# A change to a kernel

A Trainium2 kernel in Tile for eight cores. Each change is traced through the code before it is run; then its result is given, and at the end why.

## The reference

~~~python
import numpy as np
import jax
import jax.numpy as jnp
def _softmax(x, axis=-1):
    return jax.nn.softmax(x, axis=axis)
def _gelu(x):
    return jax.nn.gelu(x, approximate=True)
def _silu(x):
    return jax.nn.silu(x)
def _sigmoid(x):
    return jax.nn.sigmoid(x)
def _layernorm(x, axis=-1, eps=1e-05):
    m = jnp.mean(x, axis=axis, keepdims=True)
    v = jnp.var(x, axis=axis, keepdims=True)
    return (x - m) / jnp.sqrt(v + eps)
def _scatter_add(tgt, idx, src, axis=0):
    return tgt.at[idx].add(src)
def _segment_sum(src, seg, n):
    return jax.ops.segment_sum(src, seg, n)
kernel_name = 'mk_sandwich_d1_jaxref_r2_b403cd'
def setup_float32(seed: int=0):
    np.random.seed(seed)
    _w = jnp.asarray
    def _L0_attn_setup():
        import jax, jax.numpy as jnp
        import numpy as np
        H = 16
        W = 64
        NEG = -1000000000.0
        def _neighborhood(t, nb):
            tp = jnp.pad(t, ((0, 0), (W, W), (0, 0), (0, 0)))
            idx = jnp.arange(nb)[:, None] * W + jnp.arange(3 * W)[None, :]
            return tp[:, idx]
        key = jax.random.key(0)
        k0, k1, k2 = jax.random.split(key, 3)
        B, N, C = (2, 2048, 512)
        x = jax.random.normal(k0, (B, N, C), dtype=jnp.float32)
        w_qkv = jax.random.normal(k1, (C, 3 * C), dtype=jnp.float32) * 0.02
        w_out = jax.random.normal(k2, (C, C), dtype=jnp.float32) * 0.02
        b_out = jnp.zeros((C,), dtype=jnp.float32)
        return {'x': x, 'w_qkv': w_qkv, 'w_out': w_out, 'b_out': b_out}
    _L0_attn_in = _L0_attn_setup()
    def _L0_ffn_setup():
        import jax, jax.numpy as jnp
        import numpy as np
        B, N, D = (4, 1024, 512)
        SPARSITY = 0.01
        key = jax.random.key(0)
        k1, k2, k3 = jax.random.split(key, 3)
        x = jax.random.normal(k1, (B, N, D), dtype=jnp.float32)
        spatial = jax.random.normal(k2, (D, D), dtype=jnp.float32) * 0.02
        freq = jnp.fft.fft(spatial, axis=-1)
        k = int(D * SPARSITY)
        mag = jnp.abs(freq)
        kth = jax.lax.top_k(mag, k)[0][:, -1:]
        w_sparse = jnp.where(mag >= kth, freq, 0.0 + 0j)
        bias = jax.random.normal(k3, (D,), dtype=jnp.float32) * 0.01
        return {'x': x, 'w_freq_real': jnp.real(w_sparse).astype(jnp.float32), 'w_freq_imag': jnp.imag(w_sparse).astype(jnp.float32), 'bias': bias}
    _L0_ffn_in = _L0_ffn_setup()
    _d = {'L0_attn_x': _L0_attn_in['x'], 'L0_attn_w_qkv': _L0_attn_in['w_qkv'], 'L0_attn_w_out': _L0_attn_in['w_out'], 'L0_attn_b_out': _L0_attn_in['b_out'], 'L0_ffn_w_freq_real': _L0_ffn_in['w_freq_real'], 'L0_ffn_w_freq_imag': _L0_ffn_in['w_freq_imag'], 'L0_ffn_bias': _L0_ffn_in['bias']}
    _x0 = _d['L0_attn_x']
    _d['L0_attn_x'] = jax.random.normal(jax.random.fold_in(jax.random.key(0), 1), (2, 8192, 512), dtype=_x0.dtype)
    del _x0
    return _d
def reference_float32(L0_attn_x, L0_attn_w_qkv, L0_attn_w_out, L0_attn_b_out, L0_ffn_w_freq_real, L0_ffn_w_freq_imag, L0_ffn_bias):
    def _L0_attn_ref(x, w_qkv, w_out, b_out):
        import jax, jax.numpy as jnp
        import numpy as np
        H = 16
        W = 64
        NEG = -1000000000.0
        def _neighborhood(t, nb):
            tp = jnp.pad(t, ((0, 0), (W, W), (0, 0), (0, 0)))
            idx = jnp.arange(nb)[:, None] * W + jnp.arange(3 * W)[None, :]
            return tp[:, idx]
        B, N, C = x.shape
        Dh = C // H
        scale = Dh ** (-0.5)
        pad = W // 2
        nb = N // W
        qkv = (x @ w_qkv).reshape(B, N, 3, H, Dh)
        q, k, v = (qkv[:, :, 0], qkv[:, :, 1], qkv[:, :, 2])
        qb = q.reshape(B, nb, W, H, Dh)
        kn = _neighborhood(k, nb)
        vn = _neighborhood(v, nb)
        logits = jnp.einsum('bnqhd,bnkhd->bhnqk', qb, kn) * scale
        q_idx = jnp.arange(W)[:, None]
        k_idx = jnp.arange(3 * W)[None, :]
        rel = k_idx - W - q_idx
        win = (rel >= -pad) & (rel <= pad - 1)
        j_abs = jnp.arange(nb)[:, None, None] * W + (k_idx[None] - W)
        valid = win[None] & (j_abs >= 0) & (j_abs < N)
        logits = jnp.where(valid[None, None], logits, NEG)
        attn_local = jax.nn.softmax(logits, axis=-1)
        out_local = jnp.einsum('bhnqk,bnkhd->bnqhd', attn_local, vn).reshape(B, N, H, Dh)
        kg = k[:, ::W]
        vg = v[:, ::W]
        lg = jnp.einsum('bnhd,bghd->bhng', q, kg) * scale
        attn_g = jax.nn.softmax(lg, axis=-1)
        out_global = jnp.einsum('bhng,bghd->bnhd', attn_g, vg)
        out = (out_local + out_global).reshape(B, N, C)
        return out @ w_out + b_out
    def _L0_ffn_ref(x, w_freq_real, w_freq_imag, bias):
        import jax, jax.numpy as jnp
        import numpy as np
        B, N, D = (4, 1024, 512)
        SPARSITY = 0.01
        w = jax.lax.complex(w_freq_real, w_freq_imag)
        x_freq = jnp.fft.fft(x, axis=-1)
        y_freq = jnp.einsum('bnd,do->bno', x_freq, w)
        y = jnp.real(jnp.fft.ifft(y_freq, axis=-1))
        return y + bias
    x = L0_attn_x
    x = x + _layernorm(_L0_attn_ref(_layernorm(x, axis=-1), L0_attn_w_qkv, L0_attn_w_out, L0_attn_b_out), axis=-1)
    x = x + _layernorm(_L0_ffn_ref(_layernorm(x, axis=-1), L0_ffn_w_freq_real, L0_ffn_w_freq_imag, L0_ffn_bias), axis=-1)
    return x
_drawn_inputs = setup_float32
def setup_float32(seed=0):
    import zlib
    import numpy as np
    out = dict(_drawn_inputs(seed))
    spreads = {'L0_attn_b_out': (0.0, 0.1)}
    factors = {'L0_ffn_bias': 8.0}
    for name, (base, spread) in spreads.items():
        noise = np.random.default_rng([zlib.crc32(name.encode()), seed]).standard_normal(out[name].shape)
        drawn = base * np.exp(spread * noise) if base else spread * noise
        out[name] = jnp.asarray(drawn.astype(out[name].dtype))
    for name, factor in factors.items():
        out[name] = (out[name] * factor).astype(out[name].dtype)
    return out
def setup_inputs():
    return {k: jnp.asarray(v).astype(jnp.bfloat16) for k, v in setup_float32(0).items()}
def reference(**inputs):
    out = reference_float32(**{k: v.astype(jnp.float32) for k, v in inputs.items()})
    return jax.tree.map(lambda v: v.astype(jnp.bfloat16), out)
~~~

## The kernel

This version passes the check below.

~~~python
import math
import ml_dtypes
import numpy as np
import concourse.bass as bass
from concourse import mybir
F32 = mybir.dt.float32
BF16 = mybir.dt.bfloat16
ACT = mybir.ActivationFunctionType
ALU = mybir.AluOpType
NT = 2048
C = 512
H = 16
DH = 32
W = 64
EPS = 1e-5
SCALE = DH ** -0.5
def input_shard_spec():
    return {}
def _bf(a):
    return np.ascontiguousarray(np.asarray(a, np.float32)).astype(ml_dtypes.bfloat16)
def _constants(nc):
    n = np.arange(C)
    ang = 2.0 * np.pi * ((n[:, None] * n[None, :]) % C) / C
    cos, sin = np.cos(ang), np.sin(ang)
    cs = np.stack([cos.reshape(4, 128, C), (-sin).reshape(4, 128, C)], 0)
    cs = cs.transpose(2, 0, 1, 3)
    rows = []
    for r in range(8):
        cr, sr = cos[:, 64 * r:64 * r + 64], sin[:, 64 * r:64 * r + 64]
        a = np.concatenate([cr, -sr], 1).reshape(4, 128, 128)
        b = np.concatenate([sr, cr], 1).reshape(4, 128, 128)
        rows.append(np.stack([a, b], 0).transpose(2, 0, 1, 3))
    k, q = np.arange(128)[:, None], np.arange(64)[None, :]
    band = ((k - q >= 0) & (k - q <= 63)).astype(np.float32)
    edges = np.zeros((8, 128, 2, 64), np.float32)
    for r in range(8):
        first, last = band.copy(), band.copy()
        if r % 4 == 0:
            first[:32] = 0
        if r % 4 == 3:
            last[96:] = 0
        edges[r, :, 0], edges[r, :, 1] = first, last
    return dict(
        cs=nc.inline_tensor(_bf(cs), name="k_cs"),
        csr=nc.inline_tensor(_bf(np.stack(rows, 0)), name="k_csr"),
        band=nc.inline_tensor(_bf(band), name="k_band"),
        edges=nc.inline_tensor(_bf(edges), name="k_edges"),
        ident=nc.inline_tensor(_bf(np.eye(128)), name="k_ident"),
    )
def kernel(tc, ins, outs):
    nc = tc.nc
    con = _constants(nc)
    x = ins["L0_attn_x"][:, :, :].rearrange("b n c -> (b n) c")
    out = outs[0][:, :, :].rearrange("b n c -> (b n) c")
    groups = [list(range(8))]
    pid = nc.sync.partition_id()
    QN = 256
    NP = NT // QN
    on_dve = [False]
    def evac(out_ap, in_ap, act):
        if act and not on_dve[0]:
            nc.scalar.copy(out_ap, in_ap)
        else:
            nc.vector.tensor_copy(out_ap, in_ap)
    with (
        tc.sbuf_pool(name="const", bufs=1) as kp,
        tc.sbuf_pool(name="big", bufs=1) as big,
        tc.sbuf_pool(name="work", bufs=2) as wk,
        tc.sbuf_pool(name="ppool", bufs=2) as pp,
        tc.sbuf_pool(name="small", bufs=8) as sm,
        tc.tile_pool(name="dram", bufs=1, space=bass.MemoryType.DRAM) as dp,
        tc.psum_pool(name="ps_s", bufs=1) as ps_s,
        tc.psum_pool(name="ps_o", bufs=1) as ps_o,
        tc.psum_pool(name="ps_m", bufs=2) as ps_m,
    ):
        setup = tc.sbuf_pool(name="setup", bufs=1)
        su = setup.__enter__()
        row0 = pid * NT
        xs = {}
        def load_x(i, parts=1):
            t = wk.tile([128, 4, C], BF16, name="xin", bufs=2)
            n = 4 // parts
            for a in range(parts):
                nc.sync.dma_start(
                    out=t[:, n * a:n * a + n],
                    in_=x[bass.ds(row0 + 512 * i + 128 * n * a, 128 * n), :].rearrange("(t p) c -> p t c", p=128),
                )
            xs[i] = t
        wqkv = kp.tile([128, 4, 3 * C], BF16, name="wqkv")
        wv = ins["L0_attn_w_qkv"][:, :].rearrange("(k p) n -> p k n", p=128)
        ident = kp.tile([128, 128], BF16, name="ident")
        load_x(0, 4)
        xh = su.tile([64, C], BF16, name="xh")
        rl = 32 * ((pid * 511) // 8)
        rr = 32 * (((pid + 1) * 511 + 7) // 8)
        nc.sync.dma_start(out=xh[0:32, :], in_=x[bass.ds(rl, 32), :])
        nc.sync.dma_start(out=xh[32:64, :], in_=x[bass.ds(rr, 32), :])
        xg = su.tile([128, C], BF16, name="xg")
        xgv = x.rearrange("(g s) c -> g s c", s=W)
        nc.sync.dma_start(out=xg[:], in_=xgv[bass.ds((pid // 4) * 128, 128), 0, :])
        for a in (0, 2):
            nc.sync.dma_start(out=wqkv[:, :, C * a:C * a + C], in_=wv[:, :, C * a:C * a + C])
        nc.scalar.dma_start(out=ident[:], in_=con["ident"][:, :])
        nc.scalar.dma_start(out=wqkv[:, :, C:2 * C], in_=wv[:, :, C:2 * C])
        band = kp.tile([128, 64], BF16, name="band")
        nc.sync.dma_start(out=band[:], in_=con["band"][:, :])
        edges = kp.tile([128, 2, 64], BF16, name="edges")
        nc.sync.dma_start(out=edges[:], in_=con["edges"][bass.ds(pid, 1), :, :, :].rearrange("o p e q -> p (o e) q"))
        load_x(1, 2)
        csr = su.tile([128, 2, 4, 128], BF16, name="csr")
        nc.sync.dma_start(
            out=csr[:], in_=con["csr"][bass.ds(pid, 1), :, :, :, :].rearrange("o p a k n -> p (o a) k n")
        )
        wfr = su.tile([128, 2, 4, C], BF16, name="wfr")
        nc.sync.dma_start(
            out=wfr[:, 0], in_=ins["L0_ffn_w_freq_real"][:, :].rearrange("(k p) n -> p k n", p=128)
        )
        nc.sync.dma_start(
            out=wfr[:, 1], in_=ins["L0_ffn_w_freq_imag"][:, :].rearrange("(k p) n -> p k n", p=128)
        )
        cs = su.tile([128, 2, 4, C], BF16, name="cs")
        nc.sync.dma_start(out=cs[:], in_=con["cs"][:, :, :, :])
        wo_raw = su.tile([128, 4, C], BF16, name="wo_raw")
        nc.sync.dma_start(
            out=wo_raw[:], in_=ins["L0_attn_w_out"][:, :].rearrange("(k p) n -> p k n", p=128)
        )
        bo_raw = su.tile([128, C], BF16, name="bo_raw")
        nc.sync.dma_start(out=bo_raw[:], in_=ins["L0_attn_b_out"][None, :].to_broadcast([128, C]))
        bf_raw = su.tile([128, C], BF16, name="bf_raw")
        nc.sync.dma_start(out=bf_raw[:], in_=ins["L0_ffn_bias"][None, :].to_broadcast([128, C]))
        nhalf = kp.tile([128, 2], F32, name="nhalf")
        nc.gpsimd.memset(nhalf[:], -0.5)
        def rsqrt_eps(dst, src):
            n, w = src.shape[0], src.shape[1]
            nc.gpsimd.tensor_scalar(dst, src, EPS, None, op0=ALU.add)
            nc.gpsimd.tensor_tensor(dst, dst, nhalf[:n, :w], op=ALU.pow)
        warm = su.tile([128, 512], BF16, name="warm")
        masks = []
        def make_masks():
            for v in range(3):
                m = kp.tile([128, 4, 64], BF16, name=f"mask{v}")
                nc.vector.tensor_copy(m[:], band[:, None, :].to_broadcast([128, 4, 64]))
                if v == 0:
                    nc.vector.tensor_copy(m[:, 0], edges[:, 0])
                if v == 2:
                    nc.vector.tensor_copy(m[:, 3], edges[:, 1])
                masks.append(m)
        xc = big.tile([128, 16, C], BF16, name="xc")
        mv = big.tile([128, 16, 2], F32, name="mv")
        xnT = big.tile([128, 4, NT + 64], BF16, name="xnT")
        xgT = big.tile([128, 4, 128], BF16, name="xgT")
        xn_of = {}
        ln_rs, ln_mv = {}, {}
        def x_tile(key):
            return {"h": lambda: xh[:, :], "g": lambda: xg[:, :]}.get(key, lambda: xs[key // 4][:, key % 4])()
        def ln_stats(*keys):
            n = len(keys)
            rows = 64 if keys[0] == "h" else 128
            m = mv[:, keys[0]:keys[0] + n] if isinstance(keys[0], int) else sm.tile([128, 1, 2], F32, name="mvx")
            for a, key in enumerate(keys):
                st = sm.tile([128, 6], F32, name="st")
                nc.vector.bn_stats(st[:rows], x_tile(key))
                nc.vector.bn_aggr(m[:rows, a], st[:rows])
            rs = sm.tile([128, 2], F32, name="rs1")
            rsqrt_eps(rs[:rows, :n], m[:rows, :, 1])
            for a, key in enumerate(keys):
                ln_rs[key], ln_mv[key] = rs[:rows, a:a + 1], m[:rows, a, 0:1]
        def ln_apply(*keys):
            for key in keys:
                rs, m = ln_rs.pop(key), ln_mv.pop(key)
                xn = wk.tile([128, C], BF16, name="xn", bufs=4)
                rows = rs.shape[0]
                nc.vector.tensor_scalar(xn[:rows], x_tile(key), m, rs, op0=ALU.subtract, op1=ALU.mult)
                xn_of[key] = xn
        def ln_centre(*tiles):
            for i in tiles:
                nc.gpsimd.tensor_tensor(
                    xc[:, i], xs[i // 4][:, i % 4], mv[:, i, 0:1].to_broadcast([128, C]), op=ALU.subtract
                )
        def transposed(xn, rows):
            pt = ps_m.tile([128, 4, 128], BF16, name="mm")
            for k in range(4):
                nc.tensor.transpose(pt[:, k, :rows], xn[:rows, 128 * k:128 * k + 128], ident[:rows, :rows])
            return pt
        def ln_pe(i, act=True):
            pt = transposed(xn_of.pop(i), 128)
            evac(xnT[:, :, 32 + 128 * i:160 + 128 * i], pt[:], act)
        kT = big.tile([128, 4, NT + 64], BF16, name="kT")
        kgT = big.tile([128, 4, 128], BF16, name="kgT")
        v1 = big.tile([128, 17, H, DH + 1], BF16, name="v1")
        v2 = big.tile([128, 16, H, DH + 1], BF16, name="v2")
        vg = big.tile([128, H, DH + 1], BF16, name="vg")
        nc.gpsimd.memset(v1[:, :, :, DH:DH + 1], 1.0)
        nc.gpsimd.memset(vg[:, :, DH:DH + 1], 1.0)
        def proj_T(dst, src, col, act=True):
            n = dst.shape[-1]
            p = ps_m.tile([128, 512], F32, name="mm")
            for k in range(4):
                nc.tensor.matmul(
                    p[:, :n], lhsT=wqkv[:, k, col:col + 128], rhs=src[:, k, :], start=k == 0, stop=k == 3
                )
            evac(dst, p[:, :n], act)
        def proj_v(dst, src, rows, act=True):
            p = ps_m.tile([128, 512], F32, name="mm")
            for k in range(4):
                nc.tensor.matmul(
                    p[:rows], lhsT=src[:, k, :], rhs=wqkv[:, k, 2 * C:3 * C], start=k == 0, stop=k == 3
                )
            evac(dst, p[:rows].rearrange("p (h d) -> p h d", d=DH), act)
        qTs = {}
        def q_item(c, g, lo=0, hi=512):
            def fn():
                if c not in qTs:
                    qTs[c] = wk.tile([128, 4, 512], BF16, name="qT")
                proj_T(qTs[c][:, g, lo:hi], xnT[:, :, 512 * c + 32 + lo:512 * c + 32 + hi], 128 * g)
            return (1.05 * (hi - lo) / 512 + .05, fn)
        def k_item(lo, hi, g):
            def fn():
                proj_T(kT[:, g, lo:hi], xnT[:, :, lo:hi], C + 128 * g)
            return (1.05 * (hi - lo) / 512 + .05, fn)
        def kg_item(g):
            return (0.3, lambda: proj_T(kgT[:, g], xgT[:, :, :], C + 128 * g))
        def v_item(j):
            def fn():
                rows = 128 if j < 16 else 64
                proj_v(v1[:rows, j, :, 0:DH], xnT[:, :, 128 * j:128 * j + rows], rows)
            return (1.05, fn)
        def v2_item(p):
            def fn():
                lo, hi = 2 * p, 2 * p + 2
                nc.sync.dma_start(out=v2[0:64, lo:hi], in_=v1[64:128, lo:hi])
                nc.sync.dma_start(out=v2[64:128, lo:hi], in_=v1[0:64, lo + 1:hi + 1])
            return (0.0, fn)
        wo = kp.tile([128, 4, C], BF16, name="wo")
        bo = kp.tile([128, C], BF16, name="bo")
        bfb = kp.tile([128, C], BF16, name="bfb")
        def centered(dst, src):
            st = sm.tile([128, 6], F32, name="st")
            m = sm.tile([128, 2], F32, name="mvc")
            n = src.shape[0]
            nc.vector.bn_stats(st[:n], src)
            nc.vector.bn_aggr(m[:n], st[:n])
            nc.vector.tensor_scalar(dst, src, m[:n, 0:1], None, op0=ALU.subtract)
        ffm = kp.tile([128, 4, C], BF16, name="ffm")
        m_src = dp.tile([64, C], BF16, name="m_src")
        m_all = dp.tile([512, C], BF16, name="m_all")
        ab = su.tile([128, 4, 128], BF16, name="ab")
        def ab_item(o):
            def fn():
                p = ps_m.tile([128, 512], F32, name="mm")
                for a in range(2):
                    for k in range(4):
                        nc.tensor.matmul(
                            p[:, :128], lhsT=wfr[:, a, k, 128 * o:128 * o + 128], rhs=csr[:, a, k, :],
                            start=(a == 0 and k == 0), stop=(a == 1 and k == 3),
                        )
                nc.vector.tensor_scalar(ab[:, o], p[:, :128], 1.0 / C, None, op0=ALU.mult)
            return (0.6, fn)
        def m_fn():
            p = ps_m.tile([128, 512], F32, name="mm")
            for a in range(2):
                for o in range(4):
                    nc.tensor.matmul(
                        p[:64], lhsT=ab[:, o, 64 * a:64 * a + 64], rhs=cs[:, a, o, :],
                        start=(a == 0 and o == 0), stop=(a == 1 and o == 3),
                    )
            mr = su.tile([64, C], BF16, name="mr")
            centered(mr[:], p[:64])
            nc.sync.dma_start(out=m_src[:], in_=mr[:])
            with tc.collective(replica_groups=groups, shared_outs=[m_all[:]], sems=1) as cc:
                (recv,) = cc.sems
                inc = cc.remote_dma_broadcast_einops(
                    m_all[:].rearrange("a b -> (a b)"), m_src[:].rearrange("a b -> (a b)"),
                    remote_sem=recv, repeat="R c -> S (R c)",
                )
                cc.wait_inc(recv, inc, acquire=[m_all[:]])
            nc.sync.dma_start(out=ffm[:], in_=m_all[:].rearrange("(k p) n -> p k n", p=128))
        def weight_item(k):
            def fn():
                if k < 4:
                    centered(wo[:, k], wo_raw[:, k])
                else:
                    centered(bo[:], bo_raw[:])
                    centered(bfb[:], bf_raw[:])
            return (0.0, fn)
        onats, ps_of, o_of = {}, {}, {}
        def scores(u):
            p_, g = divmod(u, 4)
            q0 = QN * (p_ % 2)
            qT = qTs[p_ // 2]
            s = ps_s.tile([128, 4, 2, QN], F32, name="s")
            for b in range(4):
                for i in range(4):
                    k0 = QN * p_ + 64 * b
                    nc.tensor.matmul(
                        s[:, i, 0, 64 * b:64 * b + 64],
                        lhsT=kT[32 * i:32 * i + 32, g, k0:k0 + 128],
                        rhs=qT[32 * i:32 * i + 32, g, q0 + 64 * b:q0 + 64 * b + 64],
                        start=True, stop=True,
                    )
            for i in range(4):
                nc.tensor.matmul(
                    s[:, i, 1, :], lhsT=kgT[32 * i:32 * i + 32, g, :], rhs=qT[32 * i:32 * i + 32, g, q0:q0 + QN],
                    start=True, stop=True,
                )
            pl = pp.tile([128, 4, QN], BF16, name="pl")
            pg = pp.tile([128, 4, QN], BF16, name="pg")
            nc.scalar.activation(pl[:], s[:, :, 0, :], ACT.Exp, scale=SCALE)
            ps_of[u] = pl, pg
            return lambda: nc.scalar.activation(pg[:], s[:, :, 1, :], ACT.Exp, scale=SCALE)
        def mask(u):
            p_, pl = u // 4, ps_of[u][0]
            mk = masks[0 if p_ == 0 else 2 if p_ == NP - 1 else 1]
            nc.vector.tensor_tensor(
                pl[:].rearrange("p h (b q) -> p h b q", q=64),
                pl[:].rearrange("p h (b q) -> p h b q", q=64),
                mk[:, None, :, :].to_broadcast([128, 4, 4, 64]), op=ALU.mult,
            )
        def pv(u):
            p_, g = divmod(u, 4)
            pl, pg = ps_of.pop(u)
            if g == 0:
                onats[p_] = wk.tile([128, 2, H, DH], BF16, name="onat")
            o = ps_o.tile([128, 2, 512], F32, name="o")
            og = o[:, 1, 0:8 * (DH + 1)].rearrange("p (t h d) -> p t h d", t=2, d=DH + 1)
            ol = o[:, 0, 0:8 * (DH + 1)].rearrange("p (t h d) -> p t h d", t=2, d=DH + 1)
            for t in range(2):
                for i in range(4):
                    nc.tensor.matmul(
                        og[:, t, i, :], lhsT=pg[:, i, 128 * t:128 * t + 128], rhs=vg[:, 4 * g + i, :],
                        start=True, stop=True,
                    )
            for t in range(2):
                for i in range(4):
                    for e in range(2):
                        q0 = 128 * t + 64 * e
                        nc.tensor.matmul(
                            ol[64 * e:64 * e + 64, t, i, :], lhsT=pl[:, i, q0:q0 + 64],
                            rhs=(v1, v2)[e][:, 2 * p_ + t, 4 * g + i, :], start=True, stop=True,
                        )
            o_of[u] = o
        def normalise(u, add=None):
            p_, g = divmod(u, 4)
            o = o_of.pop(u)
            ov = o[:, :, 0:8 * (DH + 1)].rearrange("p k (a d) -> p k a d", d=DH + 1)
            r = sm.tile([128, 2, 8, 1], F32, name="r")
            nc.vector.reciprocal(r[:], ov[:, :, :, DH:DH + 1])
            on = wk.tile([128, 2, 8, DH], BF16, name="on")
            nc.vector.tensor_tensor(on[:], ov[:, :, :, 0:DH], r[:].to_broadcast([128, 2, 8, DH]), op=ALU.mult)
            (add or nc.gpsimd).tensor_tensor(
                onats[p_][:, :, 4 * g:4 * g + 4, :],
                on[:, 0].rearrange("p (t h) d -> p t h d", t=2),
                on[:, 1].rearrange("p (t h) d -> p t h d", t=2), op=ALU.add,
            )
        RC = C ** -0.5
        every, block = {}, []
        def open_block(p_):
            every.update({p_ + a: lp.tile([128, 8, 2 * C], BF16, name="every") for a in range(2)})
            block[:] = [tc.collective(
                replica_groups=groups, shared_outs=[every[p_][:], every[p_ + 1][:]], sems=4
            )]
            block.append(block[0].__enter__())
        class Tail:
            def __init__(self, p_, t0, n):
                self.p_, self.t0, self.n, self.i = p_, t0, n, 2 * p_ + t0
                self.xT = {}
            def pair(self, name):
                setattr(self, name, wk.tile([128, 2, C], BF16, name=name))
            def small(self, name):
                setattr(self, name, sm.tile([128, 2], F32, name=name))
            def y(self, a):
                t = self.t0 + a
                y = ps_m.tile([128, 512], F32, name="mm")
                for g in range(4):
                    nc.tensor.matmul(
                        y[:], lhsT=oTs[self.p_][:, g, 128 * t:128 * t + 128], rhs=wo[:, g, :],
                        start=g == 0, stop=g == 3,
                    )
                if a == 0:
                    self.pair("ysb")
                nc.vector.tensor_tensor(self.ysb[:, a], y[:], bo[:], op=ALU.add)
            def sumsq(self, src, acc):
                for a in range(self.n):
                    junk = wk.tile([128, C], BF16, name="junk")
                    nc.scalar.activation(
                        junk[:], getattr(self, src)[:, a], ACT.Square, scale=RC,
                        accum_out=getattr(self, acc)[:, a:a + 1],
                    )
            def y_sq(self):
                self.small("ss")
                self.sumsq("ysb", "ss")
            def y_rs(self):
                self.small("rsy")
                rsqrt_eps(self.rsy[:, :self.n], self.ss[:, :self.n])
            def x2(self):
                self.pair("x2c")
                for a in range(self.n):
                    nc.vector.scalar_tensor_tensor(
                        self.x2c[:, a], self.ysb[:, a], self.rsy[:, a:a + 1], xc[:, self.i + a],
                        op0=ALU.mult, op1=ALU.add,
                    )
            def x_sq(self):
                self.small("ss2")
                self.sumsq("x2c", "ss2")
            def x_rs(self):
                self.small("rs2")
                rsqrt_eps(self.rs2[:, :self.n], self.ss2[:, :self.n])
            def xm_(self):
                self.pair("xm")
                for a in range(self.n):
                    nc.gpsimd.tensor_tensor(
                        self.xm[:, a], self.x2c[:, a], mv[:, self.i + a, 0:1].to_broadcast([128, C]), op=ALU.add
                    )
            def xt(self, a):
                pt = transposed(self.x2c[:, a], 128)
                self.xT[a] = wk.tile([128, 4, 128], BF16, name="xT")
                evac(self.xT[a][:], pt[:], False)
            def u(self, a):
                u = ps_m.tile([128, 512], F32, name="mm")
                for k in range(4):
                    nc.tensor.matmul(u[:], lhsT=self.xT[a][:, k, :], rhs=ffm[:, k, :], start=k == 0, stop=k == 3)
                if a == 0:
                    self.pair("usb")
                nc.vector.scalar_tensor_tensor(
                    self.usb[:, a], u[:], self.rs2[:, a:a + 1], bfb[:], op0=ALU.mult, op1=ALU.add
                )
            def u_sq(self):
                self.small("ss3")
                self.sumsq("usb", "ss3")
            def u_rs(self):
                self.small("rz")
                rsqrt_eps(self.rz[:, :self.n], self.ss3[:, :self.n])
            def out(self):
                n, p_, i = self.n, self.p_, self.i
                mine = wk.tile([128, n, C], BF16, name=f"mine{n}", bufs=3 - n)
                for a in range(n):
                    nc.vector.scalar_tensor_tensor(
                        mine[:, a], self.usb[:, a], self.rz[:, a:a + 1], self.xm[:, a], op0=ALU.mult, op1=ALU.add
                    )
                o = C * self.t0
                cc = block[1]
                sem = cc.sems[i % 4]
                inc = cc.remote_dma_broadcast_einops(
                    every[p_][:, :, o:o + n * C], mine[:, :n].rearrange("p t c -> p (t c)"),
                    remote_sem=sem, repeat="R p f -> S p R f",
                )
                cc.wait_inc(sem, inc, acquire=[every[p_][:]])
                ov = out.rearrange("(r u p) c -> u p r c", r=8, p=128)
                for a in range(n):
                    nc.sync.dma_start(out=ov[i + a], in_=every[p_][:, :, o + C * a:o + C * a + C])
                if i % 4 + n == 4:
                    block[0].__exit__(None, None, None)
        oTs = {}
        def oT_fn(p_):
            oTs[p_] = wk.tile([128, 4, QN], BF16, name="oT")
            ov = onats[p_][:].rearrange("p t h d -> p t (h d)")
            pt = ps_m.tile([128, 4, QN], BF16, name="mm")
            for g in range(4):
                for t in range(2):
                    nc.tensor.transpose(
                        pt[:, g, 128 * t:128 * t + 128], ov[:, t, 128 * g:128 * g + 128], ident[:]
                    )
            evac(oTs[p_][:], pt[:], False)
        def ln_item(i):
            return (0.3, lambda: ln_pe(i), i)
        proj = []
        for g in range(1, 4):
            proj += [(g, k_item(0, 320, g)), (g, q_item(0, g, 0, 256)), (g, kg_item(g))]
        proj += [(4, ln_item(3)), (4, ln_item(4)), (4, v_item(3)), (4, v_item(4)), (4, v2_item(1))]
        for g in range(4):
            proj += [(4 + g, k_item(320, 576, g)), (4 + g, q_item(0, g, 256, 512))]
            proj += [(5 + g // 2, ab_item(g))]
        proj += [(7, (2.1, m_fn))]
        proj.sort(key=lambda e: e[0])
        for c in range(1, 4):
            s0 = 8 * c
            lo, hi = 512 * c + 64, 512 * c + 576
            t0 = 4 * c + 1
            last = [t0 + 2] if c == 3 else [t0 + 2, t0 + 3]
            proj += [(s0, ln_item(t0)), (s0, ln_item(t0 + 1))]
            proj += [(s0, v_item(t0)), (s0, v_item(t0 + 1)), (s0, v2_item(2 * c))]
            if c < 3:
                proj += [(s0, ln_item(i)) for i in last]
            mid = hi if c < 3 else lo + 256
            for g in range(4):
                proj += [(s0 + g, k_item(lo, mid, g)), (s0 + g, q_item(c, g, 0, 512 if c < 3 else 256))]
            if c == 3:
                proj += [(s0 + 4, ln_item(i)) for i in last]
            proj += [(s0 + 4, v_item(t0 + 2)), (s0 + 4, v_item(t0 + 3)), (s0 + 4, v2_item(2 * c + 1))]
            if c == 3:
                for g in range(4):
                    proj += [(s0 + 4 + g, k_item(mid, hi, g)), (s0 + 4 + g, q_item(c, g, 256, 512))]
        steps = 4 * NP
        pool, early, late, dve, act = ({s: [] for s in range(steps + 16)} for _ in range(5))
        for p_ in range(NP - 1):
            t, s = Tail(p_, 0, 2), 4 * p_ + 4
            short = p_ == NP - 2
            late[s + 1] += [(0.6, lambda p_=p_: oT_fn(p_))]
            early[s + 2] += [(1.05, lambda t=t: t.y(0)), (1.05, lambda t=t: t.y(1))]
            act[s + 2] += [t.y_sq]
            if short:
                act[s + 2] += [t.y_rs, t.x2, t.x_sq]
                pool[s + 3] += [t.x_rs, t.xm_]
                early[s + 3] += [(0.3, lambda t=t: t.xt(0)), (0.3, lambda t=t: t.xt(1))]
                late[s + 3] += [(1.05, lambda t=t: t.u(0)), (1.05, lambda t=t: t.u(1))]
                act[s + 3] += [t.u_sq, t.u_rs]
                continue
            pool[s + 3] += [t.y_rs]
            dve[s + 3] += [t.x2]
            act[s + 3] += [t.x_sq]
            pool[s + 4] += [t.x_rs, t.xm_]
            early[s + 4] += [(0.3, lambda t=t: t.xt(0)), (0.3, lambda t=t: t.xt(1))]
            early[s + 5] += [(1.05, lambda t=t: t.u(0)), (1.05, lambda t=t: t.u(1))]
            act[s + 5] += [t.u_sq]
            pool[s + 6] += [t.u_rs]
            dve[s + 6] += [t.out]
            if p_ % 2 == 0:
                pool[s + 6] += [lambda p_=p_: open_block(p_)]
        last_tail = t
        for k in range(5):
            dve[k + 1] += [lambda k=k: weight_item(k)[1]()]
        fixed = [sum(c for c, _ in early[s] + late[s]) for s in range(steps)]
        plan = {s: [] for s in range(steps)}
        ln_step = {}
        left = list(proj)
        for s in range(steps):
            rate = 0.0
            for d in range(s + 1, steps + 1):
                due = sum(it[0] for dl, it in left if dl <= d)
                rate = max(rate, (due + sum(fixed[s:d])) / (d - s))
            done = fixed[s]
            while left and (left[0][0] <= s + 1 or done + left[0][1][0] / 2 < rate):
                it = left.pop(0)[1]
                plan[s].append(it[:2])
                done += it[0]
                if len(it) == 3:
                    ln_step[it[2]] = s
        pairs = [(3, 4)] + [(i, i + 1) for i in range(5, 15, 2)] + [(15,)]
        for n, pair in enumerate(pairs):
            at = max(0, ln_step[pair[0]] - 3)
            if n >= 2:
                at = max(at, ln_step[pairs[n - 2][-1]])
            dve[at] += [lambda pair=pair: ln_stats(*pair)]
            dve[at + 1] += [lambda pair=pair: ln_apply(*pair)]
            pool[at + 2] += [lambda pair=pair: ln_centre(*pair)]
            if pair[-1] in (4, 8):
                pool[at + 2] += [lambda c=pair[-1] // 4 + 1: load_x(c)]
        E = mybir.EngineType
        late_pool, lp = tc.tile_pool(name="late", bufs=2, reuse_waits="tile"), None
        with tc.manual_schedule(engines={E.PE, E.Activation, E.DVE}):
            nc.vector.memset(warm[:], 0.0)
            pw = ps_m.tile([128, 512], F32, name="mm")
            for _ in range(14):
                nc.tensor.matmul(pw[:], lhsT=warm[:, 0:128], rhs=warm[:], start=True, stop=True)
            ln_stats(0)
            ln_stats(1)
            ln_apply(0)
            ln_pe(0, True)
            ln_stats(2)
            ln_apply(1)
            ln_pe(1, True)
            ln_stats("h")
            ln_apply(2)
            ln_pe(2, True)
            ln_stats("g")
            ln_apply("h")
            pt = transposed(xn_of.pop("h"), 64)
            nc.scalar.copy(xnT[:, :, 0:32], pt[:, :, 0:32])
            nc.scalar.copy(xnT[:, :, NT + 32:NT + 64], pt[:, :, 32:64])
            ln_apply("g")
            q_item(0, 0, 0, 256)[1]()
            make_masks()
            nc.vector.tensor_copy(xgT[:], transposed(xn_of.pop("g"), 128)[:])
            k_item(0, 320, 0)[1]()
            kg_item(0)[1]()
            ln_centre(0, 1, 2)
            for j in range(3):
                v_item(j)[1]()
            v2_item(0)[1]()
            proj_v(vg[:, :, 0:DH], xgT[:, :, :], 128, False)
            for s in range(steps):
                if s > 1:
                    normalise(s - 2)
                for fn in pool[s]:
                    fn()
                exp_g = scores(s)
                its = early[s] + plan[s] + late[s]
                acc, masked = 0.0, False
                for n, (cost, fn) in enumerate(its or [(0.0, lambda: None)]):
                    on_dve[0] = n == 0
                    fn()
                    acc += cost
                    on_dve[0] = False
                    if n == 0:
                        exp_g()
                    if not masked and (acc > 0.8 or n + 1 >= len(its)):
                        masked = True
                        mask(s)
                        for fn in dve[s]:
                            fn()
                for fn in act[s]:
                    fn()
                if s > 0:
                    pv(s - 1)
                if s == 8:
                    setup.__exit__(None, None, None)
                    lp = late_pool.__enter__()
            p_ = NP - 1
            ts = [Tail(p_, a, 1) for a in range(2)]
            normalise(steps - 2, nc.vector)
            pv(steps - 1)
            open_block(NP - 2)
            last_tail.out()
            oT = oTs[p_] = wk.tile([128, 4, QN], BF16, name="oT")
            ov = onats[p_][:].rearrange("p t h d -> p t (h d)")
            def o_transposed(gs):
                pt = ps_m.tile([128, 4, QN], BF16, name="mm")
                for g in gs:
                    for t in range(2):
                        nc.tensor.transpose(
                            pt[:, g, 128 * t:128 * t + 128], ov[:, t, 128 * g:128 * g + 128], ident[:]
                        )
                nc.vector.tensor_copy(oT[:, gs[0]:gs[-1] + 1], pt[:, gs[0]:gs[-1] + 1])
            o_transposed([0, 1, 2])
            normalise(steps - 1, nc.vector)
            yb = ps_s.tile([128, 4, 2, QN], F32, name="s")
            ys = [yb[:, a].rearrange("p k q -> p (k q)") for a in range(2)]
            for gs in ([0, 1, 2], [3]):
                if gs == [3]:
                    o_transposed(gs)
                for t in range(2):
                    for g in gs:
                        nc.tensor.matmul(
                            ys[t], lhsT=oT[:, g, 128 * t:128 * t + 128], rhs=wo[:, g, :],
                            start=g == 0, stop=g == 3,
                        )
            for t in range(2):
                ts[t].pair("ysb")
                nc.vector.tensor_tensor(ts[t].ysb[:, 0], ys[t], bo[:], op=ALU.add)
            for t in ts:
                t.y_sq()
                t.y_rs()
            for t in ts:
                t.x2()
            for t in ts:
                t.x_sq()
                t.x_rs()
            for t in ts:
                t.xt(0)
            for t in ts:
                t.xm_()
                t.u(0)
            for t in ts:
                t.u_sq()
                t.u_rs()
            for t in ts:
                t.out()
        late_pool.__exit__(None, None, None)
~~~

## The check

Each version is built for the chip and then run in the instruction-level simulator with its race detector on. The run must end, and the outputs must be finite and agree with the reference within bounds. A version can fail by a data race, a semaphore race, a deadlock, NaN or inf, wrong values, a read of memory that it has not written, or a refusal by the build. The simulator fills memory that was never written with NaN and refuses most reads of bytes that still belong to an earlier tile. Tile gives a tile its slot at its first write; tiles of one tag take their slots in the order in which the code first writes them, while other ready work may be reordered; a deadlock over slots is found when the kernel is built.

## Change 1, to the kernel above

~~~diff
--- before.py
+++ after.py
@@ -355,10 +355,8 @@
         RC = C ** -0.5
         every, block = {}, []
         def open_block(p_):
-            every.update({p_ + a: lp.tile([128, 8, 2 * C], BF16, name="every") for a in range(2)})
-            block[:] = [tc.collective(
-                replica_groups=groups, shared_outs=[every[p_][:], every[p_ + 1][:]], sems=4
-            )]
+            every[p_] = lp.tile([128, 8, 2 * C], BF16, name=f"every{p_ % 2}", bufs=1)
+            block[:] = [tc.collective(replica_groups=groups, shared_outs=[every[p_][:]], sems=2, stream=f"s{p_ % 2}")]
             block.append(block[0].__enter__())
         class Tail:
             def __init__(self, p_, t0, n):
@@ -439,7 +437,7 @@
                     )
                 o = C * self.t0
                 cc = block[1]
-                sem = cc.sems[i % 4]
+                sem = cc.sems[self.t0]
                 inc = cc.remote_dma_broadcast_einops(
                     every[p_][:, :, o:o + n * C], mine[:, :n].rearrange("p t c -> p (t c)"),
                     remote_sem=sem, repeat="R p f -> S p R f",
@@ -448,7 +446,7 @@
                 ov = out.rearrange("(r u p) c -> u p r c", r=8, p=128)
                 for a in range(n):
                     nc.sync.dma_start(out=ov[i + a], in_=every[p_][:, :, o + C * a:o + C * a + C])
-                if i % 4 + n == 4:
+                if self.t0 + n == 2:
                     block[0].__exit__(None, None, None)
         oTs = {}
         def oT_fn(p_):
@@ -499,11 +497,9 @@
             early[s + 2] += [(1.05, lambda t=t: t.y(0)), (1.05, lambda t=t: t.y(1))]
             act[s + 2] += [t.y_sq]
             if short:
-                act[s + 2] += [t.y_rs, t.x2, t.x_sq]
-                pool[s + 3] += [t.x_rs, t.xm_]
-                early[s + 3] += [(0.3, lambda t=t: t.xt(0)), (0.3, lambda t=t: t.xt(1))]
-                late[s + 3] += [(1.05, lambda t=t: t.u(0)), (1.05, lambda t=t: t.u(1))]
-                act[s + 3] += [t.u_sq, t.u_rs]
+                pool[s + 3] += [t.y_rs, lambda p_=p_: open_block(p_)]
+                dve[s + 3] += [t.x2]
+                act[s + 3] += [t.x_sq]
                 continue
             pool[s + 3] += [t.y_rs]
             dve[s + 3] += [t.x2]
@@ -514,8 +510,7 @@
             act[s + 5] += [t.u_sq]
             pool[s + 6] += [t.u_rs]
             dve[s + 6] += [t.out]
-            if p_ % 2 == 0:
-                pool[s + 6] += [lambda p_=p_: open_block(p_)]
+            pool[s + (5 if p_ == 0 else 3)] += [lambda p_=p_: open_block(p_)]
         last_tail = t
         for k in range(5):
             dve[k + 1] += [lambda k=k: weight_item(k)[1]()]
@@ -585,7 +580,7 @@
                     fn()
                 exp_g = scores(s)
                 its = early[s] + plan[s] + late[s]
-                acc, masked = 0.0, False
+                acc, masked = 0.0, 0
                 for n, (cost, fn) in enumerate(its or [(0.0, lambda: None)]):
                     on_dve[0] = n == 0
                     fn()
@@ -593,9 +588,12 @@
                     on_dve[0] = False
                     if n == 0:
                         exp_g()
-                    if not masked and (acc > 0.8 or n + 1 >= len(its)):
-                        masked = True
+                    end = n + 1 >= len(its)
+                    if masked < 1 and (acc > 0.8 or end):
+                        masked = 1
                         mask(s)
+                    if masked < 2 and (n >= len(early[s]) or end):
+                        masked = 2
                         for fn in dve[s]:
                             fn()
                 for fn in act[s]:
@@ -607,10 +605,6 @@
                     lp = late_pool.__enter__()
             p_ = NP - 1
             ts = [Tail(p_, a, 1) for a in range(2)]
-            normalise(steps - 2, nc.vector)
-            pv(steps - 1)
-            open_block(NP - 2)
-            last_tail.out()
             oT = oTs[p_] = wk.tile([128, 4, QN], BF16, name="oT")
             ov = onats[p_][:].rearrange("p t h d -> p t (h d)")
             def o_transposed(gs):
@@ -621,27 +615,40 @@
                             pt[:, g, 128 * t:128 * t + 128], ov[:, t, 128 * g:128 * g + 128], ident[:]
                         )
                 nc.vector.tensor_copy(oT[:, gs[0]:gs[-1] + 1], pt[:, gs[0]:gs[-1] + 1])
-            o_transposed([0, 1, 2])
-            normalise(steps - 1, nc.vector)
-            yb = ps_s.tile([128, 4, 2, QN], F32, name="s")
-            ys = [yb[:, a].rearrange("p k q -> p (k q)") for a in range(2)]
-            for gs in ([0, 1, 2], [3]):
-                if gs == [3]:
-                    o_transposed(gs)
+            def o_projected(gs):
                 for t in range(2):
                     for g in gs:
                         nc.tensor.matmul(
                             ys[t], lhsT=oT[:, g, 128 * t:128 * t + 128], rhs=wo[:, g, :],
                             start=g == 0, stop=g == 3,
                         )
+            normalise(steps - 2, nc.vector)
+            last_tail.x_rs()
+            last_tail.xt(0)
+            last_tail.xt(1)
+            pv(steps - 1)
+            o_transposed([0, 1, 2])
+            last_tail.u(0)
+            normalise(steps - 1, nc.vector)
+            last_tail.xm_()
+            yb = ps_s.tile([128, 4, 2, QN], F32, name="s")
+            ys = [yb[:, a].rearrange("p k q -> p (k q)") for a in range(2)]
+            o_projected([0, 1, 2])
+            o_transposed([3])
+            last_tail.u(1)
+            o_projected([3])
             for t in range(2):
                 ts[t].pair("ysb")
                 nc.vector.tensor_tensor(ts[t].ysb[:, 0], ys[t], bo[:], op=ALU.add)
+            last_tail.u_sq()
             for t in ts:
                 t.y_sq()
                 t.y_rs()
+            last_tail.u_rs()
             for t in ts:
                 t.x2()
+            last_tail.out()
+            open_block(NP - 1)
             for t in ts:
                 t.x_sq()
                 t.x_rs()
~~~

### Trace

**1. Hunks in order.**
- `open_block`: one tile per block, tag `every0` or `every1` with `bufs=1`, `sems=2`, `stream` s0 or s1.
- `out`: the semaphore becomes `cc.sems[self.t0]`; exit comes at `self.t0 + n == 2`.
- `short` branch (p_=6): `y_rs` and `open_block` in pool[s+3], `x2` in dve[s+3], `x_sq` in act[s+3]; the remaining stages leave the tables.
- Other tails: `open_block` for every p_, at step 9 for p_=0, else at s+3.
- Loop: `mask` and `dve` get separate triggers.
- Tail: `last_tail` stages interleave with the last pair; `o_projected` is new; `open_block(NP - 1)` follows `last_tail.out()`.

**2. Are blocks opened and closed one at a time?** s = 4p_+4.
- p_=0: opens in pool[9], out in dve[10].
- p_=1: opens 11, out 14.
- p_=2: opens 15, out 18.
- p_=5: opens 27, out 30.
- p_=6: opens 31, out after the loop.
- p_=7: opens directly after that out.

Each out has n=2 and t0=0, so 0+2 == 2 exits before the next open overwrites `block`. For p_=7, `ts[0]` gives 0+1 and does not exit; `ts[1]` gives 1+1 and exits. Every `block[1]` used is the matching one.

**3. Does `lp` exist at the first open?** `lp = late_pool.__enter__()` runs at the end of step 8, and pool[9] is the first use. `m_fn` has deadline 7, so the forcing test `left[0][0] <= s + 1` places it by step 6. Its collective is therefore closed before block 0 opens.

**4. Space and slots of `every`.** A tile is 8·1024·2 = 16384 bytes per partition. The old tag held two slots; the new tags hold one each, so the total stays 32 KiB. `every0` serves p_ 0, 2, 4, 6 and `every1` serves 1, 3, 5, 7. Could p_=2's incoming data overwrite p_=0's while the output DMA reads it? `every[2]` is a new tile in the same slot, so its first write depends on the release of `every[0]`, whose accessors include the `nc.sync.dma_start(out=ov[i + a], ...)` reads. Remote writers are held by the collective's readiness step over `shared_outs=[every[p_][:]]`; its body is not printed, but the earlier two-tile blocks reused their slots through the same interface. Locally no unordered access shows.

**5. Semaphores.** In blocks 0 to 6 only `cc.sems[0]` gets a broadcast, followed by `cc.wait_inc(sem, inc, ...)`. In block 7 `ts[0]` uses index 0 and `ts[1]` index 1, so two broadcasts in flight never share one. Can block 2's increments meet block 0's wait on s0? Block 0's wait and exit come before block 2's open in program order, and a peer must have this core's readiness for block 2. Blocks 0 and 1 carry different stream names. How a stream keeps its semaphores is not printed; no printed line lets two increments meet one wait. Leaving index 1 idle is legal by itself: the earlier blocks of four never used index 1 either.

**6. Can `dve` before `mask` break an order?** With no early items the dve functions run at n=0, possibly ahead of `mask(s)`. `mask` touches only `pl` and `mk`; the dve functions touch other tiles, such as statistics, `xn`, weights, `x2c` and `mine`. With two early items dve moves later, after the first plan or late item. Could that item be an `ln_pe` whose `ln_apply` has not been written? Apply is at `at + 1`, where `at` starts as `ln_step - 3`, or step 0 for a pair placed early. For (3, 4), due at 4, apply is in step 1, where early[1] is empty, so timing moves only earlier. For later pairs the bound `ln_step[pairs[n - 2][-1]]` has to be looked at too: at least two ln items and the v items lie between. Groups c=1 and c=2 are spread by the rate, so the usual margin is two steps. Only fixed[31] changed in the planner, from 2.7 to 0, which moves the averaged rate by at most 0.08 at step 0. A shift that removes the margin is not seen, though the complete plan was not summed.

The four `xn` slots also hold: a pair's apply is strictly after the step that transposes the pair two back.

**7. Is each stage of p_=6 present once?** `oT_fn` late[29]; its four groups are normalised by the start of step 29, since u=27 is handled there. `y` early[30], `y_sq` act[30], `y_rs` pool[31], `x2` dve[31], `x_sq` act[31]. After the loop: `x_rs`, `xt(0)`, `xt(1)`, `u(0)`, `xm_`, `u(1)`, `u_sq`, `u_rs`, `out`. `rs2` is written by `x_rs` before `u` reads it, and `usb` is allocated in `u(0)`. Step 31 with an empty list still runs: `its or [...]` gives one trip with `end` true, so mask and x2 are written.

**8. PSUM slots and a cycle in the tail.** The `mm` tag has two slots: xt0 A, xt1 B, o_transposed(0..2) A, u0 B, o_transposed([3]) A, u1 B.
- PE: xt0, xt1, pv(31), oT012, u0, projection 0..2, oT3, u1, projection 3.
- DVE: normalise(30), copy xt0, copy xt1, copy oT012, scale u0, normalise(31), copy oT3, scale u1, bias adds.

xt0 needs x2c, already written. pv(31) needs the `o` slot, freed by normalise(30). oT012 needs A, freed by the xt0 copy. u0 needs B and `xT[0]`; its DVE reader needs `rs2`, which depends on act[31] only. normalise(31) needs pv(31), issued earlier on PE. oT3 needs normalise(31) and A. Every arrow points backwards, so there is no cycle.

**9. Open accumulation.** `ys[0]` and `ys[1]` are each 4·... sliced as `yb[:, a]`: 2·256 fp32 = 2 KiB, one bank each. u1 and the transpose start groups in `mm` banks meanwhile. The Trainium skill's PSUM page says a first matmul clears written-bits only in its own bank and quadrants, so g=3 still adds to g=0..2. Correction to the size: `yb[:, a]` is [2, QN], exactly 512 values. `o_projected` reads `ys` only when called, after its assignment.

**10. Two-slot work tags with three tails.** `ts[0]` takes p_=5's slot and `ts[1]` takes p_=6's.
- `ysb`: p_=6's last read is x2 in step 31.
- `x2c`: last reads are xt, x_sq and xm_, all before `ts[1].x2()`.
- `xm`, `usb`: read by `last_tail.out()`, written before `ts[1].xm_()` and `ts[1].u(0)`.
- `xT`: read by u0 and u1 before the new xt.

`mine2` has one slot; p_=6's out waits for p_=5's send, which depends on block 5, opened at step 27 on every core. That wait is satisfiable.

**11. Engine rules.** No new kind of operand appears: `xm_` and `x_rs` stay on GpSimd with SBUF operands, and PSUM readers stay on DVE and ACT.

**12. Weighing.** No certain fault was found. The riskiest access is a peer's write into the reused `every0` slot for p_=2, closed locally by the new tile over `shared_outs=[every[p_][:]]` opened after `block[0].__exit__`. Remaining doubt lies with the stream's unprinted semaphore handling, a semaphore race if it fails. The forecast is a pass.

Verdict before the run: it passes the check (chance of passing: 77 in 100).

### Result

The version gave wrong values.

~~~text
AssertionError: relative error 6.110826e-02 > 2e-2
assert 0.06110825679780213 < 0.02
~~~

## Trying a fix

The message gives a relative error of 6.110826e-02 against a bound of 2e-2: finite values, no race. The change's single counter `masked` drops calls of `mask(s)`. When `acc` is at most 0.8 and items remain, `masked < 1` does nothing; with `early[s]` empty, `n >= len(early[s])` then sets `masked = 2`, and `masked < 1` is false for the rest of the step. Step 0 does this: `k_item(0, 320, 1)` costs 1.05*320/512+.05 = 0.706 and more items follow. `pl` stays unmasked for heads 0 to 3 of `p_` 0, so `pv` sums all 128 keys where the band keeps 64. Trace step 6 saw the early dve functions, not the lost mask. Each action needs its own flag; forcing mask first would also work but moves dve functions.

~~~diff
--- before.py
+++ after.py
@@ -581,5 +581,5 @@
                 exp_g = scores(s)
                 its = early[s] + plan[s] + late[s]
-                acc, masked = 0.0, 0
+                acc, masked, filled = 0.0, False, False
                 for n, (cost, fn) in enumerate(its or [(0.0, lambda: None)]):
                     on_dve[0] = n == 0
@@ -590,9 +590,9 @@
                         exp_g()
                     end = n + 1 >= len(its)
-                    if masked < 1 and (acc > 0.8 or end):
-                        masked = 1
+                    if not masked and (acc > 0.8 or end):
+                        masked = True
                         mask(s)
-                    if masked < 2 and (n >= len(early[s]) or end):
-                        masked = 2
+                    if not filled and (n >= len(early[s]) or end):
+                        filled = True
                         for fn in dve[s]:
                             fn()
~~~

With two flags `end` guarantees one `mask(s)` and one pass over `dve[s]` in every step, whichever trigger comes first. The dve functions keep the places at which the failing version was built and run to its end. The restored mask waits only for the `pl` exponential, issued right after `scores(s)`, and shares no tile with those functions, so a cycle is unlikely. No tile or count is added. The remaining risk is a second fault hidden behind the value error. Chance of passing: 91 in 100.

The patched version passed the check.

The pass bears out the two-flag cause: `mask(s)` and the `dve[s]` list now each run once per step. This cures the fault and keeps the change whole, with the dve functions placed as in the failing version; it was not run on a chip. The forecast's "waits only for the `pl` exponential" is too narrow: the multiply also reads `mk`, which `make_masks()` wrote. That exponential is also issued inside `scores(s)`, not after it; the one issued later, by `exp_g()`, writes `pg`. No other printed place shares a flag this way.

## Why change 1 failed

The rule is the code's own control flow: a guard that one action advances past another's test must not be reachable before that other action has run. Before the change a single boolean covered both. `mask(s)` and the `dve[s]` loop stood in the same branch, and `n + 1 >= len(its)` forced that branch by the last trip, so neither could be lost. A chip would be harmed as well, because the multiply is absent from the program.

The trace in hindsight. Step 6 went wrong. It asked "Can `dve` before `mask` break an order?" and saw that the dve functions can run at n=0, "possibly ahead of `mask(s)`". It compared buffers, but never carried the value of `masked` into the next trip. Running step 0 by hand through its second trip would have shown the loss.

Step 7's "so mask and x2 are written" holds for the empty step 31, where the single trip has `end` true, but the same test was not made on a step with several items. Step 12's "No certain fault was found" falls with step 6, and its doubt about the stream's semaphores was not what failed. The block order of step 2 recounts correctly, and the patched version passed with it unchanged.

To carry over. When one counter guards two actions that have separate triggers, run the loop by hand with the second trigger firing first, and check that the first action can still be reached.
